# A change to a kernel

A Trainium2 kernel in raw Bass. Each change is traced through the code before it is run; then its result is given, and at the end why.

## The inputs

From the reference program:

~~~python
kernel_name = 'mk_macaron_d1_jaxref_r8_b13800'
_drawn_inputs = setup_inputs
def setup_inputs(seed: int=0):
    np.random.seed(seed)
    _w = jnp.asarray
    def _L0_attn_setup():
        import math
        import jax, jax.numpy as jnp
        import numpy as np
        HEADS = 16
        key = jax.random.key(seed)
        k1, k2, k3, k4, k5 = jax.random.split(key, 5)
        B, S, D = (2, 256, 128)
        return {'x': jax.random.normal(k1, (B, S, D), dtype=jnp.float32), 'Wqkv': jax.random.normal(k2, (3 * D, D), dtype=jnp.float32) * (1.0 / math.sqrt(D)), 'bqkv': jax.random.normal(k3, (3 * D,), dtype=jnp.float32) * 0.02, 'Wo': jax.random.normal(k4, (D, D), dtype=jnp.float32) * (1.0 / math.sqrt(D)), 'bo': jax.random.normal(k5, (D,), dtype=jnp.float32) * 0.02}
    _L0_attn_in = _L0_attn_setup()
    def _L0_ffn_setup():
        import jax, jax.numpy as jnp
        import numpy as np
        D_MODEL = 128
        D_MLP = 512
        N_EXPERTS = 8
        TOP_K = 2
        BATCH = 1
        POS = 256
        key = jax.random.key(seed)
        k0, k1, k2, k3, k4 = jax.random.split(key, 5)
        s = 0.02
        x = jax.random.normal(k0, (BATCH, POS, D_MODEL), jnp.float32)
        W_gate = jax.random.normal(k1, (D_MODEL, N_EXPERTS), jnp.float32) * s
        We_gate = jax.random.normal(k2, (N_EXPERTS, D_MODEL, D_MLP), jnp.float32) * s
        We_in = jax.random.normal(k3, (N_EXPERTS, D_MODEL, D_MLP), jnp.float32) * s
        We_out = jax.random.normal(k4, (N_EXPERTS, D_MLP, D_MODEL), jnp.float32) * s
        return {'x': x, 'W_gate': W_gate, 'We_gate': We_gate, 'We_in': We_in, 'We_out': We_out}
    _L0_ffn_in = _L0_ffn_setup()
    _d = {'L0_attn_x': _L0_attn_in['x'], 'L0_attn_Wqkv': _L0_attn_in['Wqkv'], 'L0_attn_bqkv': _L0_attn_in['bqkv'], 'L0_attn_Wo': _L0_attn_in['Wo'], 'L0_attn_bo': _L0_attn_in['bo'], 'L0_ffn_W_gate': _L0_ffn_in['W_gate'], 'L0_ffn_We_gate': _L0_ffn_in['We_gate'], 'L0_ffn_We_in': _L0_ffn_in['We_in'], 'L0_ffn_We_out': _L0_ffn_in['We_out']}
    _x0 = _d['L0_attn_x']
    _d['L0_attn_x'] = jax.random.normal(jax.random.fold_in(jax.random.key(seed), 1), (4, 512, 128), dtype=_x0.dtype)
    del _x0
    return _d
def setup_inputs(seed=0):
    import zlib
    import numpy as np
    out = dict(_drawn_inputs(seed))
    spreads = {}
    factors = {'L0_attn_bqkv': 5.671,
     'L0_attn_bo': 2.837,
     'L0_ffn_W_gate': 8.0,
     'L0_ffn_We_gate': 7.041,
     'L0_ffn_We_in': 7.02,
     'L0_ffn_We_out': 7.017}
    for name, (base, spread) in spreads.items():
        noise = np.random.default_rng([zlib.crc32(name.encode()), seed]).standard_normal(out[name].shape)
        drawn = base * np.exp(spread * noise) if base else spread * noise
        out[name] = jnp.asarray(drawn.astype(out[name].dtype))
    for name, factor in factors.items():
        out[name] = (out[name] * factor).astype(out[name].dtype)
    return out
~~~

## The kernel

This version passes the check below. Parts that the changes do not touch are left out, as marked.

~~~python
import concourse.bass as bass
from concourse import mybir
from contextlib import ExitStack
B, S, D = 4, 512, 128
HEADS, HD = 16, 8
F, E = 512, 8
P = 128
TILES = B * S // P
SLOTS = -(-(2 * TILES + E - 1) // 4) * 4
BLK = S // HEADS
NB = P // BLK
G = D // HD
GC = P // BLK
NC = G // GC
KROWS = 3 * HD
WE = 3072
EPS = 1e-5
def tile_no(it, c):
    return c if it is None else it * 4 + c
def half_no(it, c):
    return c // 2 if it is None else it * 2 + c // 2
def quarter_no(it, c):
    return c // 4 if it is None else it + c // 4
def wait(eng, sem, value):
    if isinstance(value, int) and value <= 0:
        return
    eng.wait_ge(sem, value)
def wait_apart(eng, sem, value, ready):
    value = value if isinstance(value, int) else eng.snap(value)
    eng.wait_ge(ready, 1)
    eng.wait_ge(sem, value)
def macaron_kernel(nc, x_in, w_gate_up, w_down, w_att, w_router, b_qk, b_v, b_o, out,
# ... lines 33 to 35 left out
    ALU = mybir.AluOpType
    ACT = mybir.ActivationFunctionType
    X = mybir.AxisListType.X
    ds = bass.ds
    ctx = ExitStack()
    with ctx:
        def sb(name, shape, dt=f32):
            return ctx.enter_context(nc.sbuf_tensor(name, shape, dt))
        def ps(name, shape):
            return ctx.enter_context(nc.psum_tensor(name, shape, f32))
        def sem(name):
            return ctx.enter_context(nc.semaphore(name))
# ... lines 48 to 68 left out
        before = sb("before", [P, E, E])
# ... lines 70 to 96 left out
        yg = sb("yg", [P, 2, 2, D])
# ... lines 98 to 127 left out
        def q_st(r):
            return stack[:, 1024 * r:1024 * r + S]
        def k_st(r):
            return stack[:, 1024 * r + S:1024 * r + 2 * S]
# ... lines 132 to 135 left out
        PVB = ps("PVB", [P, 512])
        MISC = ps("MISC", [P, 512])
        SB = [S0, S1]
        ST = [ST0, ST1]
# ... lines 140 to 147 left out
        const_ready, pool_step = sem("const_ready"), sem("pool_step")
# ... lines 149 to 172 left out
        ffn = [Phase(0), Phase(1)]
# ... lines 174 to 179 left out
        a_mT, a_negm, a_mhop = sem("a_mT"), sem("a_negm"), sem("a_mhop")
        a_mrow = [sem(f"a_mrow{r}") for r in range(4)]
# ... lines 182 to 185 left out
        stored_out = sem("stored_out")
        a_pool_step, a_ob, a_bn, a_rec = map(sem, ("a_pool_step", "a_ob", "a_bn", "a_rec"))
        class Steps:
            def __init__(self, eng, s):
                self.eng, self.s, self.n = eng, s, 0
            def link(self, ins):
                self.n += 1
                ins.then_inc(self.s, 1)
                self.eng.wait_ge(self.s, self.n)
        def sync_program(sp):
# ... lines 196 to 220 left out
            with sp.Fori(0, TILES // 4) as it:
                sp.wait_ge(q.combined, it * 4 + 4)
                sp.dma_start(out.rearrange("(n p) d -> p n d", p=P)[:, ds(it * 4, 4), :],
                             x_sb[:, ds(it * 4, 4), :]).then_inc(stored_out, 16)
            sp.wait_ge(stored_out, 16 * (TILES // 4))
        def slots_sp(sp, f):
            q = ffn[f]
            def load(it, c):
                j, r = tile_no(it, c), c % 4
                wait(sp, q.xgT, j - 3 if not isinstance(j, int) or j >= 4 else 0)
                sp.dma_start(xg[:, r, :], slot_x[ds(j * P, P), :]).then_inc(q.xg[r], 16)
            def store(it, c):
                j, r = tile_no(it, c), c % 2
                sp.wait_ge(q.y, j + 1)
                sp.dma_start(slot_y[ds(j * P, P), :], y_out[:, r, :]).then_inc(q.stored[r], 16)
            sp.wait_ge(q.sent, 16 * 2 * TILES)
            if f == 0:
                sp.wait_ge(w_lo_done, E)
            else:
                sp.wait_ge(a_pv, 2 * TILES)
            ahead = 7
# ... lines 242 to 250 left out
                store(None, c)
        def attention_sp(sp):
            def qk_write(it, c):
                n = tile_no(it, c)
                sp.wait_ge(a_qkl, n + 1)
                rows = qk_hop[c % 2].rearrange("k (b r) (g t) -> k (r g) b t", b=NB, g=G)
                for k, part, h in ((0, 0, 0), (0, 1, 1), (0, 2, 0), (1, 0, 0), (1, 1, 0), (1, 2, 1)):
                    sp.dma_start(rows[k, P * part:P * (part + 1)],
                                 qk_hl[:, k, h, :].rearrange("p (b t) -> p b t", t=BLK).bitcast(f32)).then_inc(a_hop, 16)
            def qk_read(it, c):
                n, r = tile_no(it, c), c % 4
                sp.wait_ge(a_hop, n * 96 + 96)
                wait(sp, a_st, n * 8 - 24 if not isinstance(n, int) or n >= 4 else 0)
                sp.dma_start(stack[:, 1024 * r:1024 * (r + 1)].rearrange("p (k s) -> p k s", k=2).bitcast(f32),
                             qk_hop[c % 2].rearrange("k p s -> p k s")).then_inc(a_stacked[r], 16)
            def fill_qz(it, c, b):
                n = tile_no(it, c)
                wait(sp, a_s, n * 16 + NC * b - 12)
                sp.dma_start(qz[32 * b:32 * b + KROWS, b, :].bitcast(f32), qk_hop[c % 2, 0, 32 * b:32 * b + KROWS, :])\
                    .then_inc(a_qz[b], 16)
            def max_write(it, c):
                sp.wait_ge(a_negm, tile_no(it, c) + 1)
                sp.dma_start(max_hop, neg_m[:, :].bitcast(f32)).then_inc(a_mhop, 16)
            def max_read(it, c):
                n, r = tile_no(it, c), c % 4
                sp.wait_ge(a_mhop, n * 16 + 16)
                for b in range(NB):
                    row = 32 * b + KROWS
                    sp.dma_start(q_st(r)[row:row + 1, :].bitcast(f32),
                                 max_hop[NC * b:NC * (b + 1), :].rearrange("(o a) s -> o (a s)", o=1))\
                        .then_inc(a_mrow[r], 16)
            def out_hop(it, c):
                n = tile_no(it, c)
                sp.wait_ge(a_o, n + 1)
                sp.dma_start(att_hop, o_sb[:, :]).then_inc(a_ohop, 16)
                sp.wait_ge(a_ohop, n * 16 + 16)
                wait(sp, a_vals, n)
                src = att_hop.rearrange("(b k d) (g t) -> k (d g) b t", b=NB, k=4, g=G)
                for k in range(2):
                    sp.dma_start(nd[:, k, :].rearrange("p (b t) -> p b t", b=NB), src[k]).then_inc(a_nd, 16)
            def turn(it, c):
                ok = lambda n: it is not None or 0 <= n < TILES
                if ok(c + 2):
                    fill_qz(it, c + 2, 3)
                if ok(c + 3):
                    qk_write(it, c + 3)
                if ok(c + 1):
                    max_write(it, c + 1)
                if ok(c + 1):
                    max_read(it, c + 1)
                if ok(c + 3):
                    qk_read(it, c + 3)
                if ok(c - 1):
                    out_hop(it, c - 1)
                if ok(c + 3):
                    for b in range(3):
                        fill_qz(it, c + 3, b)
            for_turns(sp, turn)
        def for_turns(eng, turn):
            for c in range(-4, 2):
                turn(None, c)
            with eng.Fori(0, 2) as it:
                for c in range(2, 6):
                    turn(it, c)
            for c in range(10, TILES + 2):
                turn(None, c)
        def gpsimd_program(pool):
# ... lines 318 to 338 left out
            pool.iota(slot_j[:, :], pattern=[[1, SLOTS]], base=0, channel_multiplier=0,
                      allow_small_or_imprecise_dtypes=True).then_inc(const_ready, 1)
            pool.wait_ge(const_ready, 1)
            for f in range(2):
                route_pool(pool, st, f)
# ... lines 344 to 356 left out
        def rstd_chain(pool, link, m, r):
            c = [halves[:, k * 4:k * 4 + m.shape[1]] for k in range(3)]
            link(pool.tensor_tensor(out=r[:, :, 1], in0=m[:, :, 1], in1=c[2], op=ALU.add))
            link(pool.tensor_tensor(out=r[:, :, 0], in0=r[:, :, 1], in1=c[0], op=ALU.pow))
            link(pool.tensor_tensor(out=r[:, :, 2], in0=r[:, :, 0], in1=r[:, :, 0], op=ALU.mult))
            link(pool.tensor_tensor(out=r[:, :, 2], in0=r[:, :, 2], in1=r[:, :, 1], op=ALU.mult))
            link(pool.tensor_tensor(out=r[:, :, 2], in0=r[:, :, 2], in1=c[0], op=ALU.mult))
            link(pool.tensor_tensor(out=r[:, :, 2], in0=r[:, :, 2], in1=c[1], op=ALU.add))
            return pool.tensor_tensor(out=r[:, :, 3], in0=r[:, :, 2], in1=r[:, :, 0], op=ALU.mult)
        def route_pool(pool, st, f):
            q = ffn[f]
            for i in range(TILES // 4):
                pool.wait_ge(q.stats, i + 1)
                rstd_chain(pool, st.link, mv[:, 4 * i:4 * i + 4, :], rs[:, 4 * i:4 * i + 4, :]).then_inc(q.rstd, 1)
        def scatter_pool(pool, f):
            q = ffn[f]
            pool.wait_ge(q.pos, 1)
            for n in range(TILES):
                for k in range(2):
                    pool.indirect_dma_start(slot_x, bass.IndirectOffsetOnAxis(ap=pos[:, n, k:k + 1], axis=0),
                                            xn_all[:, n, :], None).then_inc(q.sent, 16)
        def gather(pool, f, n, turn_no, r):
            q = ffn[f]
            wait(pool, q.combined, n - 1)
            pool.tensor_copy(out=pos_now[:, r, :], in_=pos[:, ds(n, 1), :].rearrange("p a k -> p (a k)"))\
                .then_inc(q.pos_now, 1)
            pool.wait_ge(q.pos_now, n + 1)
            pool.tensor_tensor(out=carrier[:, :], in0=halves[:, 0:1], in1=halves[:, 0:1], op=ALU.add)
            for k in range(2):
                pool.indirect_dma_start(yg[:, r, k, :], None, slot_y,
                                        bass.IndirectOffsetOnAxis(ap=pos_now[:, r, k:k + 1], axis=0))\
                    .then_inc(q.gathered[r], 16)
        def attention_pool(pool, st):
            q = ffn[0]
# ... lines 391 to 394 left out
            def rest(it, c):
                n = tile_no(it, c)
                pool.wait_ge(a_stats, n + 1)
                steps = [0]
                def link(ins):
                    steps[0] += 1
                    ins.then_inc(a_pool_step, 1)
                    pool.wait_ge(a_pool_step, n * 6 + steps[0])
                rstd_chain(pool, link, mv[:, 0:1, :], rs[:, 0:1, :]).then_inc(a_rstd, 1)
            def normalise(it, c):
                n = tile_no(it, c)
                pool.wait_ge(a_rec, n + 1)
                wait(pool, a_vl, n)
                pool.tensor_tensor(out=vals[:, :], in0=nd[:, 0, :], in1=nd[:, 1, :], op=ALU.mult).then_inc(a_vals, 1)
            def residual(it, c):
                n = tile_no(it, c)
                pool.wait_ge(a_oA, n + 1)
                xt = x_sb[:, ds(n, 1), :].rearrange("p a d -> p (a d)")
                pool.tensor_tensor(out=oA[:, :], in0=oA[:, :], in1=bo_sb[:, :], op=ALU.add).then_inc(a_ob, 1)
                pool.wait_ge(a_ob, n + 1)
                pool.tensor_tensor(out=xt, in0=xt, in1=oA[:, :], op=ALU.add).then_inc(a_x, 1)
            def turn(it, c):
                ok = lambda n: it is not None or 0 <= n < TILES
                if ok(c - 2):
                    normalise(it, c - 2)
                if ok(c + 4):
                    rest(it, c + 4)
                if ok(c - 2):
                    residual(it, c - 2)
                if ok(c + 5):
                    gather(pool, 0, tile_no(it, c + 5), half_no(it, c + 5) + 1, (c + 5) % 2)
# ... lines 426 to 446 left out
        def route_act(act, f):
            q = ffn[f]
            for i in range(TILES // 4):
                act.wait_ge(q.xT, i + 1)
                wait(act, q.logit, i)
                act.activation(xr_h, S0[:, :], ACT.Copy).then_inc(q.xhi, 1)
                act.wait_ge(q.logit, i + 1)
                wait(act, q.lg, i)
                act.activation(lgB[:, :, :], S1[:, 0:64].rearrange("p (k h e) -> p k h e", k=4, h=2)[:, :, 1, :],
                               ACT.Copy).then_inc(q.lgB, 1)
            act.wait_ge(q.gap, 1)
            act.activation(e2[:, :], e2[:, :], ACT.Exp).then_inc(q.exp2, 1)
        def slots_act(act, f):
            q = ffn[f]
            def turn(it, c):
                ok = lambda n: it is not None or 0 <= n < SLOTS
                j = tile_no(it, c)
                if ok(c + 1):
                    act.wait_ge(q.xgT, j + 2)
                    wait(act, q.up, j)
                    act.activation(xg_h[:, (c + 1) % 2, :], xg_p, ACT.Copy).then_inc(q.xgh, 1)
                if ok(c):
                    act.wait_ge(q.gate, j + 1)
                    wait(act, q.h, j - 1)
                    act.activation(s_act[:, c % 2, :], gate_p[c % 2], ACT.Silu).then_inc(q.silu, 1)
                if ok(c - 1):
                    act.wait_ge(q.hT, j)
                    wait(act, q.outp, j - 2)
                    act.activation(hT_h[:, (c - 1) % 2, :], hT_p[(c - 1) % 2], ACT.Copy).then_inc(q.hTh, 1)
                if ok(c - 2):
                    act.wait_ge(q.outp, j - 1)
                    wait(act, q.y, j - 2)
                    act.activation(yB[:, :], y_p[:, D:2 * D], ACT.Copy).then_inc(q.yB, 1)
            slot_turns(act, turn)
        def slot_turns(eng, turn):
            for c in range(-1, 4):
                turn(None, c)
            with eng.Fori(0, SLOTS // 4 - 2) as it:
                for c in range(4, 8):
                    turn(it, c)
            for c in range(SLOTS - 4, SLOTS + 2):
                turn(None, c)
        def attention_act(act):
            def exps(it, c, k):
                n, cp, b = tile_no(it, c), k // NB, k % NB
                act.wait_ge(a_st, n * 8 + k + 1)
                wait(act, a_pv, n * 2 + cp - 1)
                act.activation(prob[:, cp, b, :, :].rearrange("p c s -> p (c s)"), ST[k % 2][:, :], ACT.Exp,
                               scale=HD ** -0.5).then_inc(a_exp, 1)
            def fill_kz(it, c, b):
                n, r = tile_no(it, c), c % 4
                act.wait_ge(a_stacked[r], quarter_no(it, c) * 16 + 16)
                wait(act, a_st, n * 8 + b - 3)
                rows = slice(32 * b, 32 * b + KROWS + 1)
                act.activation(kz[rows, b, :], k_st(r)[rows, :].bitcast(f32), ACT.Copy).then_inc(a_kz, 1)
            def negm(it, c):
                n = tile_no(it, c)
                act.wait_ge(a_mT, n + 1)
                wait(act, a_mhop, n * 16)
                act.activation(neg_m[:, :], MISC[0:NB * NC, 0:P], ACT.Copy, scale=-1.0).then_inc(a_negm, 1)
            def xa_evac(it, c):
                n = tile_no(it, c)
                act.wait_ge(a_xT, n + 1)
                wait(act, a_vp, n)
                act.activation(xa_f[:, :], MISC[:, 0:P], ACT.Copy)
                act.activation(xa[:, 0, :], MISC[:, 0:P], ACT.Copy).then_inc(a_xah, 1)
            def qk_evac(it, c):
                n = tile_no(it, c)
                act.wait_ge(a_qk, n + 1)
                wait(act, a_hop, n * 96)
                for k in range(2):
                    ins = act.activation(qk_hl[:, k, 0, :], MISC[:, P * (k + 1):P * (k + 2)], ACT.Identity,
                                         bias=bqk_sb[:, k:k + 1])
                ins.then_inc(a_qkh, 1)
            def o_evac(it, c):
                n = tile_no(it, c)
                act.wait_ge(a_pv, n * 2 + 2)
                wait(act, a_ohop, n * 16)
                act.activation(o_sb[:, :], PVB[:, :], ACT.Copy).then_inc(a_o, 1)
            def vals_hi(it, c):
                n = tile_no(it, c)
                act.wait_ge(a_vals, n + 1)
                wait(act, a_op, n)
                act.activation(vh[:, 0, :], vals[:, :], ACT.Copy).then_inc(a_vh, 1)
            def op_evac(it, c):
                n = tile_no(it, c)
                act.wait_ge(a_op, n + 1)
                wait(act, a_oA, n)
                act.activation(oB[:, :], MISC[:, 2 * P:3 * P], ACT.Copy).then_inc(a_oB, 1)
            def turn(it, c):
                ok = lambda n: it is not None or 0 <= n < TILES
                for k in range(8):
                    if k == 0 and ok(c + 3):
                        qk_evac(it, c + 3)
                    if ok(c):
                        exps(it, c, k)
                    if k >= NB and ok(c + 1):
                        fill_kz(it, c + 1, k - NB)
                    if k == 1 and ok(c + 1):
                        negm(it, c + 1)
                    if k == 2 and ok(c - 2):
                        vals_hi(it, c - 2)
                    if k == 2 and ok(c - 1):
                        o_evac(it, c - 1)
                    if k == 4 and ok(c - 2):
                        op_evac(it, c - 2)
                    if k == 6 and ok(c + 4):
                        xa_evac(it, c + 4)
            for_turns(act, turn)
        def vector_program(dve):
            st = Steps(dve, dve_step)
            dve.wait_ge(const_ready, 1)
            for f in range(2):
                norm_dve(dve, st, f)
                if f == 0:
                    dve.wait_ge(small_hi, 3)
                    dve.tensor_tensor(w_qk[:, :, 1, :], w_small[:, 0:2 * D].rearrange("p (k d) -> p k d", k=2),
                                      w_qk[:, :, 0, :].bitcast(f32), ALU.subtract)
                    dve.tensor_tensor(w_o[:, D:2 * D], w_small[:, 2 * D:3 * D], w_o[:, 0:D].bitcast(f32), ALU.subtract)
                    dve.tensor_tensor(w_r[:, E:2 * E], w_small[:, 4 * D:4 * D + E], w_r[:, 0:E].bitcast(f32),
                                      ALU.subtract).then_inc(small_done, 1)
                route_dve(dve, st, f)
                if f == 0:
                    with dve.Fori(0, E // 4) as it:
                        for r in range(4):
                            dve.wait_ge(w_hi_done, it * 4 + r + 1)
                            we = w_exp[:, ds(it * 4 + r, 1), :].rearrange("p a c -> p (a c)")
                            gu = we[:, 0:2048].rearrange("p (k h f) -> p k h f", k=2, h=2)
                            dn = we[:, 2048:3072].rearrange("p (c h d) -> p c h d", c=4, h=2)
                            dve.tensor_tensor(gu[:, :, 1, :], stage[:, r, 0:1024].rearrange("p (k f) -> p k f", k=2),
                                              gu[:, :, 0, :].bitcast(f32), ALU.subtract)
                            dve.tensor_tensor(dn[:, :, 1, :], stage[:, r, 1024:1536].rearrange("p (c d) -> p c d", c=4),
                                              dn[:, :, 0, :].bitcast(f32), ALU.subtract).then_inc(w_lo_done, 1)
                slots_dve(dve, f)
                if f == 0:
                    attention_dve(dve)
            q = ffn[1]
            with dve.Fori(0, TILES // 2) as it:
                for c in range(2):
                    combine(dve, 1, it * 2 + c, it + 1, c)
        def combine(dve, f, n, turn_no, r):
            q = ffn[f]
            dve.wait_ge(q.gathered[r], turn_no * 32)
            xt = x_sb[:, ds(n, 1), :].rearrange("p a d -> p (a d)")
            w = wts[:, ds(n, 1), :].rearrange("p a k -> p (a k)")
            dve.scalar_tensor_tensor(out=xt, in0=yg[:, r, 0, :], scalar=w[:, 0:1], in1=xt, op0=ALU.mult, op1=ALU.add)\
                .then_inc(q.half, 1)
            dve.wait_ge(q.half, n + 1)
            dve.scalar_tensor_tensor(out=xt, in0=yg[:, r, 1, :], scalar=w[:, 1:2], in1=xt, op0=ALU.mult, op1=ALU.add)\
                .then_inc(q.combined, 1)
        def norm_dve(dve, st, f):
            q = ffn[f]
            if f == 0:
                dve.wait_ge(x_loaded, 16)
            else:
                dve.wait_ge(a_x, TILES)
            for i in range(TILES // 4):
                for k in range(4):
                    ins = dve.bn_stats(st6[:, 4 * i + k, :], x_sb[:, 4 * i + k, :])
                st.link(ins)
                for k in range(4):
                    ins = dve.bn_aggr(mv[:, 4 * i + k, :], st6[:, 4 * i + k, :])
                ins.then_inc(q.stats, 1)
            for i in range(TILES // 4):
                dve.wait_ge(q.rstd, i + 1)
                for k in range(4):
                    n = 4 * i + k
                    ins = dve.tensor_scalar(out=xn_all[:, n, :], in0=x_sb[:, n, :], scalar1=mv[:, n, 0:1],
                                            scalar2=rs[:, n, 3:4], op0=ALU.subtract, op1=ALU.mult)
                ins.then_inc(q.xn, 1)
        def route_dve(dve, st, f):
            q = ffn[f]
            link = st.link
            for i in range(TILES // 4):
# ... lines 621 to 623 left out
                ins = dve.tensor_tensor(lg[:, 4 * i:4 * i + 4, :],
                                        S1[:, 0:64].rearrange("p (k h e) -> p k h e", k=4, h=2)[:, :, 0, :],
                                        lgB[:, :, :], ALU.add)
                ins.then_inc(q.lg, 1)
            dve.wait_ge(q.lg, TILES // 4)
# ... lines 629 to 631 left out
            def first_of_max(logits, m, one):
                link(dve.tensor_reduce(m[:, :], logits, X, ALU.max))
                link(dve.tensor_tensor(r1[:, :, :], logits, wide(m[:, :]), ALU.is_equal))
                link(dve.tensor_tensor(r1[:, :, :], r1[:, :, :], rev_b, ALU.mult))
                link(dve.tensor_reduce(kk[:, :], r1[:, :, :], X, ALU.max))
                link(dve.tensor_tensor(one[:, :, :], r1[:, :, :], wide(kk[:, :]), ALU.is_equal))
            first_of_max(lg[:, :, :], m1, one1)
            link(dve.scalar_tensor_tensor(out=r2[:, :, :], in0=one1[:, :, :], scalar=-3e38, in1=lg[:, :, :],
                                          op0=ALU.mult, op1=ALU.add))
            first_of_max(r2[:, :, :], m2, one2)
            dve.tensor_tensor(e2[:, :], m2[:, :], m1[:, :], ALU.subtract).then_inc(q.gap, 1)
            dve.tensor_tensor(sel[:, :, :], one1[:, :, :], one2[:, :, :], ALU.add).then_inc(q.sel, 1)
            dve.wait_ge(q.exp2, 1)
            link(dve.tensor_scalar(out=kk[:, :], in0=e2[:, :], scalar1=1.0, scalar2=2.0, op0=ALU.add, op1=ALU.mult))
            link(dve.reciprocal(wts[:, :, 0], kk[:, :]))
            link(dve.tensor_tensor(wts[:, :, 1], wts[:, :, 0], e2[:, :], ALU.mult))
            dve.wait_ge(q.rank, 1)
            link(dve.tensor_copy(n_e[:, :], MISC[:, 128:128 + E]))
            link(dve.tensor_tensor(cmp[:, :, :], thr[:, :].unsqueeze(1).to_broadcast([P, E, TILES]),
                                   n_e[:, :].unsqueeze(2).to_broadcast([P, E, TILES]), ALU.is_lt))
            link(dve.tensor_reduce(sl_e[:, :], cmp[:, :, :], X, ALU.add))
            link(dve.tensor_tensor(mm[:, :, :], before[:, :, :], sl_e[:, :].unsqueeze(1).to_broadcast([P, E, E]), ALU.mult))
            link(dve.tensor_reduce(off[:, :], mm[:, :, :], X, ALU.add))
            dve.tensor_tensor(incl[:, :], off[:, :], sl_e[:, :], ALU.add)
            link(dve.tensor_scalar(out=offs[:, :], in0=off[:, :], scalar1=float(P), scalar2=None, op0=ALU.mult))
            link(dve.tensor_tensor(r1[:, :, :], MISC[:, 0:P].rearrange("p (n e) -> p n e", e=E),
                                   offs[:, :].unsqueeze(1).to_broadcast(te), ALU.add))
            dve.tensor_tensor(r2[:, :, :], r1[:, :, :], one1[:, :, :], ALU.mult)
            link(dve.tensor_tensor(r1[:, :, :], r1[:, :, :], one2[:, :, :], ALU.mult))
            dve.tensor_reduce(posf[:, :, 0], r2[:, :, :], X, ALU.add)
            link(dve.tensor_reduce(posf[:, :, 1], r1[:, :, :], X, ALU.add))
            dve.tensor_copy(pos[:, :, :], posf[:, :, :]).then_inc(q.pos, 1)
            link(dve.tensor_tensor(se[:, :, :], incl[0:1, :].unsqueeze(1).to_broadcast([1, SLOTS, E]),
                                   slot_j[:, :].unsqueeze(2).to_broadcast([1, SLOTS, E]), ALU.is_le))
            link(dve.tensor_reduce(sef[:, :], se[:, :, :], X, ALU.add))
            link(dve.tensor_scalar(out=sef[:, :], in0=sef[:, :], scalar1=float(E - 1), scalar2=float(WE),
                                   op0=ALU.min, op1=ALU.mult))
            dve.tensor_copy(slot_w[:, :], sef[:, :]).then_inc(q.slotw, 1)
        def slots_dve(dve, f):
            q = ffn[f]
            def turn(it, c):
                ok = lambda n: it is not None or 0 <= n < SLOTS
                j = tile_no(it, c)
                if ok(c + 1):
                    dve.wait_ge(q.xgh, j + 2)
                    dve.tensor_tensor(xg_l[:, (c + 1) % 2, :], xg_p, xg_h[:, (c + 1) % 2, :].bitcast(f32),
                                      ALU.subtract).then_inc(q.xgl, 1)
                if ok(c):
                    dve.wait_ge(q.silu, j + 1)
                    dve.wait_ge(q.up, j + 1)
                    wait(dve, q.hT, j - 1)
                    dve.tensor_tensor(h_act[:, c % 2, :], up_p[c % 2], s_act[:, c % 2, :], ALU.mult).then_inc(q.h, 1)
                if ok(c - 1):
                    dve.wait_ge(q.hTh, j)
                    dve.tensor_tensor(hT_l[:, (c - 1) % 2, :], hT_p[(c - 1) % 2], hT_h[:, (c - 1) % 2, :].bitcast(f32),
                                      ALU.subtract).then_inc(q.hTl, 1)
                if ok(c - 2):
                    dve.wait_ge(q.yB, j - 1)
                    wait(dve, q.stored[c % 2], half_no(it, c - 2) * 16)
                    dve.tensor_tensor(y_out[:, c % 2, :], y_p[:, 0:D], yB[:, :], ALU.add).then_inc(q.y, 1)
            slot_turns(dve, turn)
        def attention_dve(dve):
            def norm(it, c):
                n = tile_no(it, c)
                combine(dve, 0, n, half_no(it, c) + 1, c % 2)
                wait_apart(dve, ffn[0].combined, n + 1, const_ready)
                dve.bn_stats(st6[:, 0, :], x_sb[:, ds(n, 1), :].rearrange("p a d -> p (a d)")).then_inc(a_bn, 1)
                wait_apart(dve, a_bn, n + 1, const_ready)
                dve.bn_aggr(mv[:, 0, :], st6[:, 0, :]).then_inc(a_stats, 1)
            def xn(it, c):
                n = tile_no(it, c)
                dve.wait_ge(a_rstd, n + 1)
                dve.tensor_scalar(out=xn_t[:, c % 2, :], in0=x_sb[:, ds(n, 1), :].rearrange("p a d -> p (a d)"),
                                  scalar1=mv[:, 0, 0:1], scalar2=rs[:, 0, 3:4], op0=ALU.subtract, op1=ALU.mult)\
                    .then_inc(a_xn, 1)
            def xa_lo(it, c):
                n = tile_no(it, c)
                dve.wait_ge(a_xah, n + 1)
                dve.tensor_tensor(xa[:, 1, :], xa_f[:, :], xa[:, 0, :].bitcast(f32), ALU.subtract).then_inc(a_xal, 1)
            def qk_lo(it, c):
                n = tile_no(it, c)
                dve.wait_ge(a_qkh, n + 1)
                for k in range(2):
                    ins = dve.scalar_tensor_tensor(out=qk_hl[:, k, 1, :], in0=MISC[:, P * (k + 1):P * (k + 2)],
                                                   scalar=bqk_sb[:, k:k + 1], in1=qk_hl[:, k, 0, :].bitcast(f32),
                                                   op0=ALU.add, op1=ALU.subtract)
                ins.then_inc(a_qkl, 1)
            def v_add(it, c):
                n = tile_no(it, c)
                dve.wait_ge(a_vp, n + 1)
                if it is None and n == 0:
                    dve.wait_ge(v_ones, 1)
                wait(dve, a_pv, n * 2 - 6 if not isinstance(n, int) or n >= 4 else 0)
                dve.tensor_tensor(v_st[:, c % 4, :, :, 0:HD],
                                  MISC[:, 3 * P:4 * P].rearrange("p (b c d) -> p b c d", b=NB, c=NC),
                                  bv_sb[:, :].rearrange("p (c d) -> p c d", c=NC).unsqueeze(1).to_broadcast([P, NB, NC, HD]),
                                  ALU.add).then_inc(a_v, 1)
            def row_max(it, c, u):
                n = tile_no(it, c)
                dve.wait_ge(a_s, n * 16 + u + 1)
                dve.tensor_reduce(mx[:, c % 2, u:u + 1], SB[u % 2][:, :], X, ALU.max).then_inc(a_max, 1)
            def reciprocals(it, c):
                n = tile_no(it, c)
                dve.wait_ge(a_nd, n * 32 + 32)
                dve.reciprocal(nd[:, 1, :], nd[:, 1, :]).then_inc(a_rec, 1)
            def vals_lo(it, c):
                n = tile_no(it, c)
                dve.wait_ge(a_vh, n + 1)
                dve.tensor_tensor(vh[:, 1, :], vals[:, :], vh[:, 0, :].bitcast(f32), ALU.subtract).then_inc(a_vl, 1)
            def project(it, c):
                n = tile_no(it, c)
                dve.wait_ge(a_oB, n + 1)
                wait(dve, a_x, n)
                dve.tensor_tensor(oA[:, :], MISC[:, P:2 * P], oB[:, :], ALU.add).then_inc(a_oA, 1)
            def turn(it, c):
                ok = lambda n: it is not None or 0 <= n < TILES
                for u in range(16):
                    if ok(c + 2):
                        row_max(it, c + 2, u)
                    if u == 0 and ok(c + 3):
                        qk_lo(it, c + 3)
                    if u == 2 and ok(c - 2):
                        reciprocals(it, c - 2)
                    if u == 4 and ok(c + 4):
                        norm(it, c + 4)
                    if u == 6 and ok(c + 3):
                        v_add(it, c + 3)
                    if u == 7 and ok(c - 2):
                        vals_lo(it, c - 2)
                    if u == 10 and ok(c - 2):
                        project(it, c - 2)
                    if u == 10 and ok(c + 4):
                        xn(it, c + 4)
                    if u == 14 and ok(c + 4):
                        xa_lo(it, c + 4)
            for_turns(dve, turn)
        def tensor_program(pe):
            pe.wait_ge(const_ready, 1)
            for f in range(2):
                route_pe(pe, f)
                slots_pe(pe, f)
                if f == 0:
                    attention_pe(pe)
        def route_pe(pe, f):
            q = ffn[f]
            for i in range(TILES // 4):
                pe.wait_ge(q.xn, i + 1)
                wait(pe, q.xlo, i)
                for k in range(4):
                    ins = pe.transpose(S0[:, P * k:P * (k + 1)], xn_all[:, 4 * i + k, :], ident[:, :])
                ins.then_inc(q.xT, 1)
                pe.wait_ge(q.xlo, i + 1)
                if i == 0 and f == 0:
                    pe.wait_ge(small_done, 1)
                wait(pe, q.lg, i)
                for k in range(4):
# ... lines 788 to 798 left out
        def slots_pe(pe, f):
# ... lines 800 to 804 left out
            def turn(it, c):
                ok = lambda n: it is not None or 0 <= n < SLOTS
                j = tile_no(it, c)
                if c % 4 == 0:
                    lo, hi = (c - 4, c + 4) if it is not None else (max(c - 4, 0), min(c + 4, SLOTS))
                    _, vals_ = nc.values_load_multi_w_load_instructions(
                        slot_w[0:1, ds(tile_no(it, lo), hi - lo)], engines=[mybir.EngineType.PE], min_val=0, max_val=WE * (E - 1),
                        skip_runtime_bounds_check_because="slot_w is min(., E - 1) * WE")
                    w_col.update(zip(range(lo, hi), vals_))
                w_up, w_down = w_col.get(c), w_col.get(c - 2)
                if ok(c):
                    wait(pe, q.xgl, j + 1)
                if ok(c + 1):
                    pe.wait_ge(q.xg[(c + 1) % 4], quarter_no(it, c + 1) * 16 + 16)
                    pe.transpose(xg_p, xg[:, (c + 1) % 4, :], ident[:, :]).then_inc(q.xgT, 1)
                if ok(c):
                    xh, xl = xg_h[:, c % 2, :], xg_l[:, c % 2, :]
                    for dst, free, done, base in ((gate_p[c % 2], q.silu, q.gate, 0), (up_p[c % 2], q.h, q.up, 1024)):
                        wait(pe, free, j - 1)
                        pe.matmul(dst, xh, flat[:, ds(w_up + base, F)], start=True, stop=False)
                        pe.matmul(dst, xh, flat[:, ds(w_up + (base + F), F)], start=False, stop=False)
                        pe.matmul(dst, xl, flat[:, ds(w_up + base, F)], start=False, stop=True).then_inc(done, 1)
                if ok(c - 1):
                    pe.wait_ge(q.h, j)
                    wait(pe, q.hTl, j - 2)
                    r = (c - 1) % 2
                    for k in range(4):
                        ins = pe.transpose(hT_p[r][:, P * k:P * (k + 1)], h_act[:, r, P * k:P * (k + 1)], ident[:, :])
                    ins.then_inc(q.hT, 1)
                if ok(c - 2):
                    pe.wait_ge(q.hTl, j - 1)
                    wait(pe, q.y, j - 2)
                    r = c % 2
                    for k in range(4):
                        for part, src in enumerate((hT_h, hT_l)):
                            ins = pe.matmul(y_p, src[:, r, P * k:P * (k + 1)], flat[:, ds(w_down + (2048 + 256 * k), 2 * D)],
                                            start=(k == 0 and part == 0), stop=(k == 3 and part == 1))
                    ins.then_inc(q.outp, 1)
            slot_turns(pe, turn)
        def attention_pe(pe):
            def cols(t, b, c=None):
                t = t[:, b, :]
                return t if c is None else t[:, P * c:P * (c + 1)]
            def scores_for_max(it, c, u):
                n, r = tile_no(it, c), c % 4
                b, ch = u // NC, u % NC
                if ch == 0:
                    if b == 0:
                        pe.wait_ge(a_stacked[r], quarter_no(it, c) * 16 + 16)
                    pe.wait_ge(a_qz[b], n * 16 + 16)
                wait(pe, a_max, n * 16 + u - 1)
                pe.matmul(SB[u % 2][:, :], qz[:, b, P * ch:P * (ch + 1)], k_st(r), start=True, stop=True).then_inc(a_s, 1)
            def scores(it, c, k):
                n, r = tile_no(it, c), c % 4
                cp, b = k // NB, k % NB
                if k == 0:
                    pe.wait_ge(a_mrow[r], quarter_no(it, c) * 64 + 64)
                if cp == 0:
                    pe.wait_ge(a_kz, n * NB + b + 1)
                wait(pe, a_exp, n * 8 + k - 1)
                for cc in range(2):
                    ch = 2 * cp + cc
                    ins = pe.matmul(ST[k % 2][:, 512 * cc:512 * (cc + 1)], kz[:, b, P * ch:P * (ch + 1)], q_st(r),
                                    start=True, stop=True)
                ins.then_inc(a_st, 1)
            def values(it, c, cp, cc):
                n = tile_no(it, c)
                if cc == 0:
                    pe.wait_ge(a_exp, n * 8 + 4 * cp + 4)
                if cp == 0 and cc == 0:
                    pe.wait_ge(a_v, n + 1)
                    wait(pe, a_o, n)
                for b in range(NB):
                    ins = pe.matmul(PVB[32 * b:32 * b + 32, :], v_st[:, c % 4, b, 2 * cp + cc, :], prob[:, cp, b, cc, :],
                                    start=(cp == 0 and cc == 0), stop=(cp == 1 and cc == 1))
                if cc == 1:
                    ins.then_inc(a_pv, 1)
            def max_t(it, c):
                n = tile_no(it, c)
                pe.wait_ge(a_max, n * 16 + 16)
                if it is not None or n + 2 < TILES:
                    pe.wait_ge(a_qkl, n + 3)
                else:
                    pe.wait_ge(a_oA, n - 3)
                pe.transpose(MISC[0:NB * NC, 0:P], mx[:, c % 2, :], ident[:, :]).then_inc(a_mT, 1)
            def x_t(it, c):
                n = tile_no(it, c)
                pe.wait_ge(a_xn, n + 1)
                if it is not None or n >= 6:
                    pe.wait_ge(a_oA, n - 5)
                else:
                    wait(pe, a_v, n)
                pe.transpose(MISC[:, 0:P], xn_t[:, c % 2, :], ident[:, :]).then_inc(a_xT, 1)
            def qk(it, c):
                n = tile_no(it, c)
                pe.wait_ge(a_xal, n + 1)
                for k in range(2):
                    o = MISC[:, P * (k + 1):P * (k + 2)]
                    pe.matmul(o, w_qk[:, k, 0, :], xa[:, 0, :], start=True, stop=False)
                    pe.matmul(o, w_qk[:, k, 0, :], xa[:, 1, :], start=False, stop=False)
                    ins = pe.matmul(o, w_qk[:, k, 1, :], xa[:, 0, :], start=False, stop=True)
                ins.then_inc(a_qk, 1)
            def v(it, c):
                n = tile_no(it, c)
                if it is not None or n >= 2:
                    pe.wait_ge(a_negm, n - 1)
                else:
                    pe.wait_ge(a_qkl, n + 1)
                wv = w_small[:, 3 * D:4 * D].rearrange("p (i c) -> p i c", i=GC)
                for b in range(NB):
                    for g in range(GC):
                        ins = pe.matmul(MISC[32 * g:32 * g + 32, 3 * P + 32 * b:3 * P + 32 * b + 32],
                                        xa_f[:, BLK * b:BLK * (b + 1)], wv[:, g, :], start=True, stop=True)
                ins.then_inc(a_vp, 1)
            def project(it, c):
                n = tile_no(it, c)
                pe.wait_ge(a_vl, n + 1)
                if it is not None or n + 5 < TILES:
                    pe.wait_ge(a_v, n + 6)
                elif n + 3 < TILES:
                    pe.wait_ge(a_negm, n + 4)
                pe.matmul(MISC[:, P:3 * P], vh[:, 0, :], w_o[:, :], start=True, stop=False)
                pe.matmul(MISC[:, P:3 * P], vh[:, 1, :], w_o[:, :], start=False, stop=True).then_inc(a_op, 1)
            def turn(it, c):
                ok = lambda n: it is not None or 0 <= n < TILES
                for k in range(8):
                    if k == 1 and ok(c + 1):
                        max_t(it, c + 1)
                    if ok(c):
                        scores(it, c, k)
                    if ok(c + 2):
                        scores_for_max(it, c + 2, 2 * k)
                        scores_for_max(it, c + 2, 2 * k + 1)
                    if k < 2 and ok(c - 1):
                        values(it, c - 1, 1, k)
                    if k == 2 and ok(c + 3):
                        v(it, c + 3)
                    if k == 4 and ok(c - 2):
                        project(it, c - 2)
                    if k == 6 and ok(c + 4):
                        x_t(it, c + 4)
                    if 5 <= k < 7 and ok(c):
                        values(it, c, 0, k - 5)
                    if k == 7 and ok(c + 4):
                        qk(it, c + 4)
            for_turns(pe, turn)
        block = ctx.enter_context(nc.Block())
        block.sync(sync_program)
        block.gpsimd(gpsimd_program)
        block.scalar(scalar_program)
        block.vector(vector_program)
        block.tensor(tensor_program)
_OUT_SHAPE = (B, S, D)
def kernel(**inputs):
    import numpy as np
    import concourse.bacc as bacc
    from concourse.bass_utils import run_bass_kernel_spmd as run
    nc = bacc.Bacc("TRN2", target_bir_lowering=False, num_devices=1)
    i = {k.replace("L0_", ""): np.asarray(v) for k, v in inputs.items()}
    w = i["attn_Wqkv"].reshape(G, 3, HD, D)
    b = i["attn_bqkv"].reshape(G, 3, HD)
    wq, wk = (w[:, k].transpose(2, 1, 0).reshape(D, D) for k in (0, 1))
    wo = i["attn_Wo"].reshape(D, G, HD).transpose(2, 1, 0).reshape(D, D)
    wv = w[:, 2].reshape(NC, GC, HD, D).transpose(3, 1, 0, 2).reshape(D, D)
    bv = b[:, 2].reshape(NC, GC, HD).transpose(1, 0, 2).reshape(GC, 1, NC * HD)
    arrays = {
# ... lines 971 to 980 left out
    aps = {k: nc.dram_tensor(k, v.shape, f32, kind="ExternalInput").ap() for k, v in arrays.items()}
    out = nc.dram_tensor("out", (B * S, D), f32, kind="ExternalOutput").ap()
    scratch = [nc.dram_tensor(n, s, f32, kind="Internal").ap() for n, s in (
# ... lines 984 to 990 left out
~~~

## The check

Each version is built for the chip and then run in the instruction-level simulator with its race detector on. The run must end, and the outputs must be finite and agree with the reference within bounds. A version can fail by a data race, a semaphore race, a deadlock, NaN or inf, wrong values, a read of memory that it has not written, or a refusal by the build. The simulator fills memory that was never written with NaN and refuses most reads of bytes that still belong to an earlier tile. The race detector takes semaphore waits and drains, with what follows from them, as order. Queue order serves between TensorE's matmuls and transposes, except in the row-tile case below; on another engine it does not order a compute instruction's write after an earlier compute instruction's read, whatever the distance. It also counts as data races, when nothing orders them, two engines on one PSUM bank and 32-partition quadrant, reads included; two matmuls from different row tiles of one tiling mode into one bank and quadrant; and two Pool instructions in which different Q7 cores both read or both write the same 16 partitions, the cores being counted from each operand's start partition. A wait on an engine's compute instruction covers its earlier compute instructions. Most reads of SBUF or PSUM bytes last written under another tensor's name are refused, padding included.

## Change 1, to the kernel above

~~~diff
--- before.py
+++ after.py
@@ -536,22 +536,22 @@
             def turn(it, c):
                 ok = lambda n: it is not None or 0 <= n < TILES
                 for k in range(8):
-                    if k == 0 and ok(c + 3):
-                        qk_evac(it, c + 3)
+                    if k == 0 and ok(c + 1):
+                        negm(it, c + 1)
+                    if k == 6 and ok(c + 4):
+                        xa_evac(it, c + 4)
+                    if k == 7 and ok(c + 4):
+                        qk_evac(it, c + 4)
                     if ok(c):
                         exps(it, c, k)
                     if k >= NB and ok(c + 1):
                         fill_kz(it, c + 1, k - NB)
-                    if k == 1 and ok(c + 1):
-                        negm(it, c + 1)
                     if k == 2 and ok(c - 2):
                         vals_hi(it, c - 2)
                     if k == 2 and ok(c - 1):
                         o_evac(it, c - 1)
-                    if k == 4 and ok(c - 2):
+                    if k == 3 and ok(c - 2):
                         op_evac(it, c - 2)
-                    if k == 6 and ok(c + 4):
-                        xa_evac(it, c + 4)
             for_turns(act, turn)
         def vector_program(dve):
             st = Steps(dve, dve_step)
@@ -583,17 +583,18 @@
             q = ffn[1]
             with dve.Fori(0, TILES // 2) as it:
                 for c in range(2):
-                    combine(dve, 1, it * 2 + c, it + 1, c)
-        def combine(dve, f, n, turn_no, r):
-            q = ffn[f]
-            dve.wait_ge(q.gathered[r], turn_no * 32)
+                    for k in range(2):
+                        combine(dve, 1, it * 2 + c, it + 1, c, k)
+        def combine(dve, f, n, turn_no, r, k):
+            q = ffn[f]
+            if k == 0:
+                dve.wait_ge(q.gathered[r], turn_no * 32)
+            else:
+                dve.wait_ge(q.half, n + 1)
             xt = x_sb[:, ds(n, 1), :].rearrange("p a d -> p (a d)")
             w = wts[:, ds(n, 1), :].rearrange("p a k -> p (a k)")
-            dve.scalar_tensor_tensor(out=xt, in0=yg[:, r, 0, :], scalar=w[:, 0:1], in1=xt, op0=ALU.mult, op1=ALU.add)\
-                .then_inc(q.half, 1)
-            dve.wait_ge(q.half, n + 1)
-            dve.scalar_tensor_tensor(out=xt, in0=yg[:, r, 1, :], scalar=w[:, 1:2], in1=xt, op0=ALU.mult, op1=ALU.add)\
-                .then_inc(q.combined, 1)
+            dve.scalar_tensor_tensor(out=xt, in0=yg[:, r, k, :], scalar=w[:, k:k + 1], in1=xt, op0=ALU.mult, op1=ALU.add)\
+                .then_inc(q.combined if k else q.half, 1)
         def norm_dve(dve, st, f):
             q = ffn[f]
             if f == 0:
@@ -691,12 +692,14 @@
                     dve.tensor_tensor(y_out[:, c % 2, :], y_p[:, 0:D], yB[:, :], ALU.add).then_inc(q.y, 1)
             slot_turns(dve, turn)
         def attention_dve(dve):
-            def norm(it, c):
-                n = tile_no(it, c)
-                combine(dve, 0, n, half_no(it, c) + 1, c % 2)
+            def combined(it, c, k):
+                combine(dve, 0, tile_no(it, c), half_no(it, c) + 1, c % 2, k)
+            def stats(it, c):
+                n = tile_no(it, c)
                 wait_apart(dve, ffn[0].combined, n + 1, const_ready)
                 dve.bn_stats(st6[:, 0, :], x_sb[:, ds(n, 1), :].rearrange("p a d -> p (a d)")).then_inc(a_bn, 1)
-                wait_apart(dve, a_bn, n + 1, const_ready)
+            def moments(it, c):
+                wait_apart(dve, a_bn, tile_no(it, c) + 1, const_ready)
                 dve.bn_aggr(mv[:, 0, :], st6[:, 0, :]).then_inc(a_stats, 1)
             def xn(it, c):
                 n = tile_no(it, c)
@@ -748,22 +751,28 @@
                 for u in range(16):
                     if ok(c + 2):
                         row_max(it, c + 2, u)
-                    if u == 0 and ok(c + 3):
-                        qk_lo(it, c + 3)
-                    if u == 2 and ok(c - 2):
+                    if u == 1 and ok(c - 2):
                         reciprocals(it, c - 2)
-                    if u == 4 and ok(c + 4):
-                        norm(it, c + 4)
-                    if u == 6 and ok(c + 3):
+                    if ok(c + 4):
+                        if u in (2, 3):
+                            combined(it, c + 4, u - 2)
+                        if u == 4:
+                            stats(it, c + 4)
+                        if u == 5:
+                            moments(it, c + 4)
+                    if u == 5 and ok(c + 3):
                         v_add(it, c + 3)
-                    if u == 7 and ok(c - 2):
+                    if u == 6 and ok(c - 2):
                         vals_lo(it, c - 2)
-                    if u == 10 and ok(c - 2):
+                    if u == 8 and ok(c - 2):
                         project(it, c - 2)
-                    if u == 10 and ok(c + 4):
-                        xn(it, c + 4)
-                    if u == 14 and ok(c + 4):
-                        xa_lo(it, c + 4)
+                    if ok(c + 4):
+                        if u == 9:
+                            xn(it, c + 4)
+                        if u == 12:
+                            xa_lo(it, c + 4)
+                        if u == 15:
+                            qk_lo(it, c + 4)
             for_turns(dve, turn)
         def tensor_program(pe):
             pe.wait_ge(const_ready, 1)
@@ -928,8 +937,10 @@
             def turn(it, c):
                 ok = lambda n: it is not None or 0 <= n < TILES
                 for k in range(8):
-                    if k == 1 and ok(c + 1):
+                    if k == 0 and ok(c + 1):
                         max_t(it, c + 1)
+                    if k == 7 and ok(c + 4):
+                        qk(it, c + 4)
                     if ok(c):
                         scores(it, c, k)
                     if ok(c + 2):
@@ -939,14 +950,12 @@
                         values(it, c - 1, 1, k)
                     if k == 2 and ok(c + 3):
                         v(it, c + 3)
-                    if k == 4 and ok(c - 2):
+                    if k == 3 and ok(c - 2):
                         project(it, c - 2)
-                    if k == 6 and ok(c + 4):
+                    if k == 5 and ok(c + 4):
                         x_t(it, c + 4)
-                    if 5 <= k < 7 and ok(c):
-                        values(it, c, 0, k - 5)
-                    if k == 7 and ok(c + 4):
-                        qk(it, c + 4)
+                    if 4 <= k < 6 and ok(c):
+                        values(it, c, 0, k - 4)
             for_turns(pe, turn)
         block = ctx.enter_context(nc.Block())
         block.sync(sync_program)
~~~

### Trace

1. The hunks, in order.
- ScalarE `turn`: `negm(c+1)` moves from k=1 to the head of k=0, `xa_evac` to the head of k=6, `qk_evac` to k=7 for tile c+4, `op_evac` to k=3. Touches MISC, `neg_m`, `qk_hl`, `oB`, `a_negm`, `a_qkh`.
- `combine` is split by `k`: k=0 waits on `q.gathered[r]`, k=1 on `q.half`.
- `norm` is split into `combined`, `stats`, `moments`, with the same waits.
- VectorE `turn`: `reciprocals` u=1, `combined` u=2,3, `stats` 4, `moments` and `v_add` 5, `vals_lo` 6, `project` 8, `xn` 9, `xa_lo` 12, `qk_lo(c+4)` 15.
- TensorE `turn`, two hunks: `max_t(c+1)` at the head of k=0, `qk(c+4)` at the head of k=7, `project` k=3, `x_t` k=5, `values(c,0,·)` k=4,5.

2. The split `combine`. For n=0: k=0 waits `gathered[0]>=32` and increments `half`; k=1 waits `half>=1` and increments `combined`. Operands `yg[:, r, k, :]` and `w[:, k:k+1]` give the two former instructions. `stats` waits `combined>=n+1`, `moments` waits `a_bn>=n+1`. The `row_max` instructions now interleaved touch only `SB` and `mx`. Values and counts are preserved.

3. Can a middle turn hang? Each wait is matched to its producer.
- `max_t(c+1)` needs `a_max>=16(c+1)+16` and `a_qkl>=c+4`; both come from u=15 of VectorE turn c-1.
- `v(c+3)` at k=2 needs `negm(c+1)`, now first in the ScalarE turn. `v_add` at u=5 follows `row_max` 5, whose matmul precedes `v`.
- TensorE `project` at k=3 needs `vals_lo` (u=6) and `v_add`. `row_max` 6 needs score matmul 6, issued at k=3 before `project`. `vals_hi` (k=2) needs Pool `normalise`, which needs `reciprocals` (u=1).
- VectorE `project` (u=8) needs `op_evac` (k=3) and score matmul 8 (k=4); both are available without `x_t`.
- `x_t` at k=5 needs u=8 and u=9; `xn` needs Pool `rest`, fed by u=5.
- `qk` at k=7 needs `xa_lo` (u=12), which needs matmul 12 (k=6) and `xa_evac`, which needs `x_t`.
- `qk_evac(c+4)` needs `a_hop>=96(c+4)`, from `qk_write(c+3)` in SP turn c, whose waits (`a_s>=16(c+2)`, `a_qkl>=c+4`) are met in turn c-1.
In the prologue, `qk_evac(1)` at c=-3 needs 96 from `qk_write(0)`, and `qk_evac(2)` needs 192 from `qk_write(1)`; both are released by the preceding `qk_lo`. No cycle appears. The prologue of `attention_pool` is left out.

4. Do two engines meet on MISC? Middle turn: `max_t` → `a_mT` → `negm` → `a_negm` → `v` → `a_vp` → `v_add` → `a_v` → `project` → `a_op` → `op_evac` → `a_oB` → VectorE `project` → `a_oA` → `x_t` → `a_xT` → `xa_evac` → `a_xah`, `a_xal` → `qk` → `a_qk` → `qk_evac` → `a_qkh` → `qk_lo` → `a_qkl` → next `max_t`. Start: `v(0)` waits `a_qkl>=1`, `x_t(1)` waits `a_v>=1`, `max_t(0)` waits `a_qkl>=3`, `v(2)` waits `a_negm>=1`. End: `max_t(14)` waits `a_oA>=11`, `project(11)` waits `a_negm>=15`, `project(13)` waits `a_vl>=14`, which covers the earlier VectorE `project(12)`. Every link is a semaphore wait, so the bank has one user at a time.

5. `qk_lo` now runs one turn earlier. Does `qk_write(c+3)` overwrite `qk_hop[(c+1)%2]` while `qk_read(c+1)` or `fill_qz(c+1, b)` still read it? It waits `a_qkl>=c+4`. That `qk_lo` follows `row_max(c+1, 15)`, which waits `a_s>=16(c+1)+16`; those matmuls stand behind `pe.wait_ge(a_stacked[r], ...)` and all four `pe.wait_ge(a_qz[b], ...)`. For tile 2: `qk_lo(2)` follows `row_max(0, 15)`. Placing `qk_lo` after the u=15 `row_max` keeps this order. `qk_hl` itself is guarded by `wait(act, a_hop, n * 96)`.

6. Small single buffers. `mx[:, (c+1)%2]` is rewritten by `row_max(c+3)`, which waits on matmuls issued after `max_t(c+1)`. `mv` is rewritten by `moments(n)` after `a_xah>=n`, which descends from `xn(n-1)`, and after `a_rstd>=n` for the Pool reads. `xa_f` is rewritten after `a_xT>=n+1`, which descends from `xn(n)`, later than `xa_lo(n-1)`. `values(c,0,0)` at k=4 keeps `wait(pe, a_o, n)` for PVB and `a_exp>=8n+4` for `prob`. These all hold.

7. `max_hop` is used without an index, one DRAM buffer for all tiles. Writer: `sp.dma_start(max_hop, neg_m...)`, behind `sp.wait_ge(a_negm, tile_no + 1)` alone. Readers: four DMAs in `max_read`, each `.then_inc(a_mrow[r], 16)`. The only printed wait on their completion is `pe.wait_ge(a_mrow[r], quarter_no(it, c) * 64 + 64)` in `scores` at k=0. Before the change, `max_t(c+1)` at k=1 came after `scores(c, 0)`, and `negm(c+1)` came after `exps(c, 0)`, so `a_negm>=c+2` implied that `max_read(c)` had landed. Is that still so?

8. Tiles 0 and 1 by hand. `max_read(0)` is issued in SP turn -1; `max_write(1)` in SP turn 0.
- SP waits between them: `a_hop>=288` (`qk_write(2)`, issued earlier), `a_s>=20, 24, 28, 32`, `a_qkl>=4`, `a_negm>=2`. `out_hop` has not started.
- `a_s>=32` and `a_qkl>=4` come from turn -1, in which TensorE runs no `scores`.
- `negm(1)` now opens ScalarE turn 0, before `exps(0, 0)`. It waits `a_mT>=2` and `a_mhop>=16`; the latter is the completion of `max_write(0)`, not of the reads. The earlier `fill_kz(0, b)` waits `a_stacked[0]>=16`, a DMA from turn -3.
- `max_t(1)` now opens TensorE turn 0, before `scores(0, 0)`, and waits `a_max>=32`, `a_qkl>=4`.
No path passes through `a_mrow[0]>=64`, nor through any DMA issued after `max_read(0)`. The Trainium skill, "DMA: Bandwidth & Descriptors", states that nothing orders DMAs across the 16 engines and that the dependent DMA must wait on the completion semaphore of the first; sharing the SP queue is no substitute. So `max_write(1)` writes `max_hop` unordered against the four reads of `max_read(0)`.

9. Middle and last trips. For c=5, SP also waits `a_ohop` in `out_hop(3)`, a later DMA on the same queue, but the same page says completion is not FIFO per issuing engine. `scores(5, 0)` again comes after `max_t(6)`. The gap repeats up to `max_write(15)` against `max_read(14)`.

10. Remaining places. No shape, operand space or allocation changes; `yg`, `wts` and `x_sb` are read under the names that wrote them. `max_read(n)` into `q_st(r)` still follows `qk_read(n)` through `a_stacked`, `a_s`, `a_max`, `a_mT`, `a_negm`, `a_mhop`.

11. Weighing. Steps 2 to 6 find no hang, no bank conflict and unchanged arithmetic. Steps 7 to 9 find a missing order on every schedule: the write of `max_hop` for tile n+1 against the reads for tile n, first at tiles 0 and 1. The reads probably finish in time, so the values may well stay right, but the race detector counts waits and not timing. The forecast is a data race on `max_hop` in DRAM.

Verdict before the run: it fails with a data race (chance of passing: 6 in 100).

### Result

The version failed with a data race.

~~~text
RaceCondition: Single-core race (core 0)
WRITE(max_hop) without proper synchronization with prior op READ(max_hop) that updates a_mrow0 to 16, but this WRITE only waited on a_mrow0 >= 0. Both are SDMA packets (numbered per (queue, engine) ring, over the whole run, in the order their producers registered them): prior is packets on HWDGE queue of SP (qSPDynamicHW) engines 0 (#137 on engine 0); current is packets on HWDGE queue of SP (qSPDynamicHW) engines 0,1,2,3,4,5,6,7,8,9,10,11,12,13,14,15 (#152 on engine 0): the two DMAs spray these bytes over their engines differently (or the simulator does not know which engine moves which byte o [cut]
Prior Instruction I-250 :  SP DMACopy wait:S[a_mhop]>=16 out=[dt.float32@stack_set+98304:[[4096, 1], [1, 512]]] in=[dt.float32@max_hop_set:[[512, 1], [1, 512]]] queue=qSPDynamicHW mode=Copy oob_is_err=True cce_op=AluOpType.bypass single_packet=False ant_dge_precooked=True  update:S[a_mrow0]+=16
Current Instruction I-272 :  SP DMACopy wait:S[a_negm]>=2 out=[dt.float32@max_hop_set:[[128, 16], [1, 128]]] in=[dt.float32@neg_m_set:[[128, 16], [1, 128]]] queue=qSPDynamicHW mode=Copy oob_is_err=True cce_op=AluOpType.bypass single_packet=False ant_dge_precooked=True  update:S[a_mhop]+=16
~~~

## Trying a fix

Steps 7 and 8 found this: I-250 is one of the reads of `max_read(0)`, raising `a_mrow0`, and I-272 is `max_write(1)`, held only by `a_negm>=2`. Its writer needs the previous tile's full 64 on `a_mrow`, for every tile.

~~~diff
--- before.py
+++ after.py
@@ -271,4 +271,5 @@
             def max_write(it, c):
                 sp.wait_ge(a_negm, tile_no(it, c) + 1)
+                wait(sp, a_mrow[(c - 1) % 4], quarter_no(it, c - 1) * 64 + 64)
                 sp.dma_start(max_hop, neg_m[:, :].bitcast(f32)).then_inc(a_mhop, 16)
             def max_read(it, c):
~~~

Each `max_write` now waits for all four reads of the tile before it: 64 on `a_mrow[0]` for tile 1, 128 for tile 5. For tile 0 the value is 0 and `wait` skips it. Those reads were issued earlier by SP and need only `a_mhop`, so no cycle arises. The early `max_t` and `negm` stay. The remaining risk is a second race, or a stall in the left-out prologue of `attention_pool`, hidden so far. Chance of passing: 87 in 100.

The patched version passed the check.

The run confirms that the one line in `max_write` cures the fault; a chip was not tried. "for every tile" is too broad: from `max_write(3)` on, the `a_ohop` wait in `out_hop` already covers reads on engine 0, so the line is needed for tiles 1 and 2. All moves stay; SP's later work in a turn may be held until the reads land. The same wait in `negm` would hold ScalarE instead.

## Why change 1 failed

`max_hop` is one DRAM buffer for all tiles, so its next write must follow the completed reads. The Trainium skill, "DMA: Bandwidth & Descriptors", says that nothing orders DMAs across the 16 engines; a full completion count does. Before the change, TensorE carried it: `scores(c, 0)` waited `a_mrow[r]` before `max_t(c + 1)`. A chip has the same missing order: a late read would take the next tile's maxima (not run).

The trace in hindsight. The forecast was right. Steps 7 and 8 decided it: they named the buffer, the missing signal and the first pair of tiles. The counts 288, 20 to 32, 4, 2 and 64 recompute. Step 9 overreaches, and step 11 leans on it. The page that step 9 cites also says that an engine's semaphore increment lands only after every earlier write from that engine, and that an HWDGE DMA uses the lowest-numbered engines. The message puts the read on engine 0, so the wait on `a_ohop` in `out_hop`, a later DMA that also uses engine 0, covers reads of that shape. That wait stands between `max_read(n)` and `max_write(n + 1)` from n=2 on, so the gap is established for tile 0 against 1 and tile 1 against 2, not up to `max_write(15)`. Step 3 leaned on Pool lines partly left out and said so. Since the patched version passes with only one wait added, the doubts of steps 3 to 6 and 10 (hang, MISC bank, `qk_hop`, small buffers) are settled for the patched version in the simulator. Step 11's "probably finish in time" is a guess, not run.

To carry over. When a reordering moves an instruction ahead of a semaphore wait on its engine, list every buffer whose reuse was ordered only through that wait. For a single DRAM hop buffer, check that the next writing DMA still follows the full completion count of the reading DMAs, or that of a later DMA on the same queue that uses every engine of those reads, or that it is itself on their queue and moves each shared byte on the same engine as they do: within one ring, a later packet's write comes after an earlier packet's read.
